# A change to a kernel

A Trainium2 kernel in raw Bass. Each change is traced through the code before it is run; then its result is given, and at the end why.

## The inputs

The reference program's inputs, by name, type and shape:

~~~text
x: float32 [6250, 256]
src: int32 [100000]
dst: int32 [100000]
edge_attr_3: float32 [100000, 3]
L0_gnn_W: float32 [256, 256]
L0_gnn_a_src: float32 [8, 32]
L0_gnn_a_dst: float32 [8, 32]
L0_gnn_edge_W: float32 [256, 3]
L0_gnn_edge_b: float32 [256]
L0_gnn_bias: float32 [256]
L0_mix_w_norm1: float32 [256]
L0_mix_w_qkv: float32 [256, 768]
L0_mix_w_out: float32 [256, 256]
L0_mix_b_out: float32 [256]
L0_mix_w_norm2: float32 [256]
L0_ffn_Wg: float32 [8, 256]
L0_ffn_bg: float32 [8]
L0_ffn_W1: float32 [8, 1024, 256]
L0_ffn_b1: float32 [8, 1024]
L0_ffn_W2: float32 [8, 256, 1024]
L0_ffn_b2: float32 [8, 256]
~~~

## The kernel

This version passes the check below. Parts that the changes do not touch are left out, as marked.

~~~python
from contextlib import ExitStack
import numpy as np
import concourse.bass as bass
from concourse import mybir
ALU = mybir.AluOpType
ACT = mybir.ActivationFunctionType
AX = mybir.AxisListType
F32 = mybir.dt.float32
BF16 = mybir.dt.bfloat16
I32 = mybir.dt.int32
P = 128
D = 256
KC = D // P
HEADS = 8
HD = D // HEADS
N = 6250
NT = 50
NP = NT * P
LAST = N // P
# ... lines 20 to 27 left out
NS = 440
SG = 4
QUAD = 4
TILES = 2 * QUAD
NQ = NS // QUAD
NG = ET // TILES
# ... lines 34 to 37 left out
SUM_BANKS = 8
# ... lines 39 to 42 left out
LN_EPS = 1e-5
# ... lines 44 to 47 left out
RL = RC * P
# ... lines 49 to 58 left out
        self.home, self.at = home, 0
    def take(self, words, dtype=F32):
        lo, self.at = self.at, self.at + words
# ... lines 62 to 80 left out
    def sem(name):
        made.append(ctx.enter_context(nc.semaphore(name)))
        return made[-1]
# ... lines 84 to 115 left out
def pipeline(eng, n, stages, unroll=2, straight=0):
    stages = [(*stage, n)[:3] for stage in stages]
    far, near = (pick(lag for lag, _, _ in stages) for pick in (max, min))
    def turn(T, r, j):
        for lag, fn, tiles in stages:
            t = T - lag if isinstance(T, int) else T + (r - lag)
            if not isinstance(T, int) or 0 <= t < tiles:
                fn(t, (r - lag) % unroll, j + (r - lag) // unroll)
    first = -(-max(far + 4, straight) // unroll) * unroll
    end = min(tiles + min(lag, 0) for lag, _, tiles in stages) // unroll * unroll
    if straight:
        first = min(first, end)
# ... lines 128 to 135 left out
def moments(V, done, stats, mean, half, var):
    m0, m1, v0, v1 = (stats[:, :, j] for j in (1, 4, 2, 5))
    V.tensor_tensor(mean[:], m0, m1, ALU.add)
    V.tensor_tensor(half[:], m0, m1, ALU.subtract)
    done(V.tensor_tensor(var[:], v0, v1, ALU.add))
    V.tensor_scalar(mean[:], mean[:], 0.5, None, ALU.mult)
    done(V.tensor_scalar(half[:], half[:], 0.5, None, ALU.mult))
    done(V.tensor_tensor(half[:], half[:], half[:], ALU.mult))
    done(V.scalar_tensor_tensor(out=var[:], in0=var[:], scalar=1.0 / D, in1=half[:], op0=ALU.mult, op1=ALU.add))
def front(nc, c, io, wall, ms, r1, x_all, hrows, htab, xTtab, xntab, wparts, src, dst_i, attr, first_node, steps,
          block_row, tile_row, dst_in, attr_in, spare, dl, keys):
    with ExitStack() as ctx:
        sb = lambda name, shape, dt=F32: ctx.enter_context(nc.sbuf_tensor(name, shape, dt))
        sem = semaphores(nc, ctx)
        R = 4
        B = NT - 1
# ... lines 152 to 159 left out
        stats = pieces.take(NT * 6).rearrange("p (t n) -> p t n", n=6)
        mean, rstd, half, var = (pieces.take(NT) for _ in range(4))
# ... lines 162 to 183 left out
        var_ready, rstd_ready, ms_ready, r1_ready = sem("var_ready"), sem("rstd_ready"), sem("ms_ready"), sem("r1_ready")
# ... lines 185 to 191 left out
        by_head = lambda ap: ap.rearrange("p (h d) -> p h d", h=HEADS)
# ... lines 193 to 253 left out
        def _(pool):
            G = nc.gpsimd
# ... lines 256 to 260 left out
            G.tensor_scalar(middle, middle, -0.5, None, ALU.add).then_inc(middle_ready, 1)
            pool.wait_ge(var_ready, 1)
            G.tensor_tensor(rstd, half, c.minus_half[:].broadcast_to([P, NT]), ALU.pow).then_inc(rstd_ready, 1)
            pool.wait_ge(ms_ready, 1)
            G.tensor_tensor(r1[:], ms[:], c.minus_half[:].broadcast_to([P, NT]), ALU.pow).then_inc(r1_ready, 1)
# ... lines 266 to 276 left out
        def _(dve):
            V, step = nc.vector, Steps()
            def done(ins):
                ins.then_inc(plan_step, 1)
                dve.wait_ge(plan_step, step.last())
# ... lines 282 to 291 left out
            V.tensor_tensor(ew_parts[:, 2, :], ew_rest, ew_parts[:, 1, :], ALU.subtract).then_inc(ew_ready, 1)
# ... lines 293 to 305 left out
            V.tensor_scalar(half, var, LN_EPS, None, ALU.add).then_inc(var_ready, 1)
# ... lines 307 to 341 left out
            every = lambda ap: ap[:, 0:B].unsqueeze(1).broadcast_to([P, SG, B])
# ... lines 343 to 365 left out
            def normalise(t, s, i):
                if again(t, R):
                    dve.wait_ge(xT_made, t - R + 1)
                    dve.wait_ge(xn_out[s], 16 * i)
                V.tensor_scalar(xn[:, s, :], x_all[:, bass.ds(t, 1)].rearrange("p o n -> p (o n)"),
                                mean[:, bass.ds(t, 1)], rstd[:, bass.ds(t, 1)], ALU.subtract, ALU.mult
                                ).then_inc(xn_ready, 1)
            def keep_rows_here(t, s, i):
                dve.wait_ge(proj_made, t + 1)
                dve.wait_ge(hrow_ready, t + 1)
                V.tensor_copy(rows_of(t), by_head(h_ps[s])[:, :, 0:HW]).then_inc(rows_ready, 1)
# ... lines 377 to 421 left out
        def _(act):
# ... lines 423 to 436 left out
            def copy_h(t, s, i):
# ... lines 438 to 440 left out
                nc.scalar.copy(by_head(hrow[:, s, :]), by_head(h_ps[s])[:, :, 1:HW + 1]).then_inc(hrow_ready, 1)
# ... lines 442 to 447 left out
def keep_rows(nc, act, g, first, mtab, msg, alpha, rows_in, rows_out, collected):
# ... lines 449 to 451 left out
    nc.scalar.copy(alpha[:, (AHEAD + g * TILES) * HEADS:(AHEAD + (g + 1) * TILES) * HEADS].rearrange(
                       "p (k h) -> p k h", k=TILES),
                   msg[:, s, :, :].rearrange("p k (h d) -> p k h d", h=HEADS)[:, :, :, HD]).then_inc(collected, 1)
def project_dense(nc, c, r1, wall, xTtab, qtab, htab, mtab, src, alpha, spare, msg, dst_i, attr, first_node, dl,
                  attr_parts, dlrows, keytab, block_row, bank_plan):
    with ExitStack() as ctx:
        sb = lambda name, shape, dt=F32: ctx.enter_context(nc.sbuf_tensor(name, shape, dt))
        sem = semaphores(nc, ctx)
# ... lines 460 to 466 left out
        scale = sb("scale", [P, 2])
        proj_made, neg_ready, v_ready, exp_ready, qk_ready = (
            sem("proj2_made"), sem("neg_ready"), sem("v_ready"), sem("exp_ready"), sem("qk_ready"))
# ... lines 470 to 475 left out
        after = sb("after", [P, SG])
# ... lines 477 to 482 left out
        ranks = used.take(NS + 1, I32)[0:1]
# ... lines 484 to 493 left out
        def _(sp):
# ... lines 495 to 515 left out
            sp.dma_start(keytab[0:1].rearrange("(o n) -> o n", o=1), c.minus_half[0:1, :]).then_inc(stored, 16)
# ... lines 517 to 533 left out
        def _(dve):
            V, step = nc.vector, Steps()
            def done(ins):
                ins.then_inc(plan_step, 1)
                dve.wait_ge(plan_step, step.last())
            V.memset(v[:, :, :, P:P + 1], 1.0).then_inc(one_ready, 1)
            def negative_part(t, s, i):
                if again(t, 2):
                    dve.wait_ge(exp_ready, t - 1)
                    dve.wait_ge(qk_ready, t - 1)
                V.tensor_copy(scale[:, s % 2:s % 2 + 1], r1[:, bass.ds(t, 1)]).then_inc(scale_ready, 1)
                dve.wait_ge(proj_made, t + 1)
                V.tensor_scalar(neg[:, s % 2, :], qk_ps[s % 2][:], 0.0, None, ALU.min).then_inc(neg_ready, 1)
            def feature_map(t, s, i):
                dve.wait_ge(exp_ready, t + 1)
# ... lines 549 to 590 left out
        def _(pe):
            def project(t, s, i):
                pe.wait_ge(xT_in[s], 16 * (i + 1))
                if again(t, 2):
                    pe.wait_ge(exp_ready, t - 1)
# ... lines 596 to 600 left out
            def sum_kv(t, s, i):
                first, last = (t == 0, t == LAST) if isinstance(t, int) else (False, False)
# ... lines 603 to 613 left out
            pe.wait_ge(exp_ready, NT)
# ... lines 615 to 619 left out
        def _(act):
            def evacuate(t, s, i):
# ... lines 622 to 625 left out
                nc.scalar.activation(v[:, s, :, 0:P], v_ps[s % 2].rearrange("p (c n) -> p c n", c=KC), ACT.Copy,
                                     scale=scale[:, s % 2:s % 2 + 1]).then_inc(v_ready, 1)
# ... lines 628 to 631 left out
                nc.scalar.activation(neg[:, s % 2, :], neg[:, s % 2, :], ACT.Exp, scale=scale[:, s % 2:s % 2 + 1]
                                     ).then_inc(exp_ready, 1)
# ... lines 634 to 640 left out
def mix_weights(nc, c, w_out, mix, ksum):
    with ExitStack() as ctx:
        sb = lambda name, shape, dt=F32: ctx.enter_context(nc.sbuf_tensor(name, shape, dt))
        sem = semaphores(nc, ctx)
        wo, kv, kvT, diag = sb("wo", [P, KC, D]), sb("kv", [P, KC, P]), sb("kvT", [P, KC, P]), sb("diag", [P, KC, P])
        sums = sb("k_sums", [P, KC])
# ... lines 647 to 658 left out
        def _(dve):
            nc.vector.memset(kv[:], 0.0).then_inc(kv_zero, 1)
            nc.vector.tensor_copy(sums[:], kv_ps[:, :, P]).then_inc(sums_ready, 1)
            dve.wait_ge(kv_zero, 1)
            for hd in range(HEADS):
                rows = slice(HD * hd % P, HD * hd % P + HD)
                nc.vector.tensor_copy(kv[rows, HD * hd // P, rows], kv_ps[rows, HD * hd // P, rows]).then_inc(kv_ready, 1)
# ... lines 666 to 689 left out
    _, blocks = nc.values_load_multi_w_load_instructions(block_row[0:1, bass.ds(q * QUAD, QUAD)], engines=[eng],
                                                         min_val=0, max_val=NT - 1,
                                                         skip_runtime_bounds_check_because=PLANNED)
    return blocks
def load_tiles(nc, eng, tile_row, q):
    _, tiles = nc.values_load_multi_w_load_instructions(tile_row[0:1, bass.ds(q * QUAD, QUAD)], engines=[eng],
# ... lines 696 to 700 left out
def spread_turns():
    turns = []
    for q in range(NQ):
        turn = max(q + 1, keep_turn(min(q, NG - 1)))
# ... lines 705 to 709 left out
def plan_banks(V, done, block_row, rows, ranks, plan):
    block, new, keep, before, rank, home = (rows[0:1, n, :] for n in range(6))
# ... lines 712 to 728 left out
        done(V.scalar_tensor_tensor(out=out, in0=keep, scalar=-float(SUM_BANKS), in1=home, op0=ALU.mult, op1=ALU.add))
def load_plan(nc, eng, plan, j, q, most):
    _, values = nc.values_load_multi_w_load_instructions(plan[0:1, j, bass.ds(q * QUAD, QUAD)], engines=[eng],
                                                         min_val=0, max_val=most,
                                                         skip_runtime_bounds_check_because=PLANNED)
# ... lines 734 to 740 left out
def score_edges_and_mix(nc, c, wparts, hrows, htab, mtab, attr_parts, dlrows, src, block_row, tile_row, alpha, s_src, msg, mix,
                        ksum, b_out, qtab, xntab, ytab, ss, keytab, key_rows, cuttab, cut_rows, cut, cuts_within):
    with ExitStack() as ctx:
        sb = lambda name, shape, dt=F32: ctx.enter_context(nc.sbuf_tensor(name, shape, dt))
        sem = semaphores(nc, ctx)
# ... lines 746 to 768 left out
        den, z = sb("den", [P, HEADS]), sb("z", [P, HEADS])
# ... lines 770 to 787 left out
        def _(sp):
# ... lines 789 to 808 left out
            def store_h(t, s, i):
                sp.wait_ge(h_ready, t + 1)
                sp.dma_start(ytab[bass.ds(t * P, P), :], h[:, s, :]).then_inc(h_out[s], 16)
# ... lines 812 to 817 left out
            for s in range(2):
                sp.wait_ge(h_out[s], 16 * len(range(s, NN, 2)))
# ... lines 820 to 878 left out
        def _(act):
            def distances(q):
# ... lines 881 to 883 left out
                nc.scalar.activation(away[:], dl_all[:, q % R, :], ACT.Abs, bias=minus_lane[:]).then_inc(away_ready, 1)
            def matches(q):
# ... lines 886 to 888 left out
                nc.scalar.activation(onehotT[:, q % 2, :, :].rearrange("p k e -> p (k e)"), away[:], ACT.Relu,
                                     bias=c.ones[:, 0:1], scale=-1.0).then_inc(onehotT_ready, 1)
# ... lines 891 to 917 left out
            def spread_s_src(T, s, i):
                for q in range(NQ):
                    if turns[q] == T:
                        tiles = load_tiles(nc, mybir.EngineType.Activation, tile_row, q)
# ... lines 922 to 926 left out
                        for k in range(QUAD):
                            nc.scalar.copy(s_src[:, q % SPREAD, 2 * k:2 * k + 2, :].rearrange("p e h -> p (e h)"),
                                           alpha[:, bass.ds((tiles[k] + AHEAD) * HEADS, 2 * HEADS)]).then_inc(spread, 1)
# ... lines 930 to 953 left out
        def _(dve):
# ... lines 955 to 976 left out
            def close(T, s, i):
                for q in range(NQ):
                    if turns[q] + 2 == T:
# ... lines 980 to 982 left out
                        mine = alpha[:, q * TILES * HEADS:(q + 1) * TILES * HEADS].rearrange("p (k h) -> p k h", k=TILES)
# ... lines 984 to 987 left out
            def normalise_q(t, s, i):
# ... lines 989 to 991 left out
                V.tensor_reduce(den[:], heads(qprod[:]), AX.X, ALU.add).then_inc(q_step, 1)
                dve.wait_ge(q_step, 4 * t + 2)
                V.tensor_scalar(den[:], den[:], ATT_EPS, None, ALU.add).then_inc(q_step, 1)
                dve.wait_ge(q_step, 4 * t + 3)
                V.reciprocal(z[:], den[:]).then_inc(q_step, 1)
# ... lines 997 to 999 left out
                V.tensor_tensor(heads(qz[:, s, :]), heads(q2[:, s, :]),
                                z[:].unsqueeze(2).broadcast_to([P, HEADS, HD]), ALU.mult).then_inc(qz_ready, 1)
# ... lines 1002 to 1020 left out
def softmax_numerators(nc, c, cut, cuts_within, alpha, a, most, ss):
    with ExitStack() as ctx:
        sb = lambda name, shape, dt=F32: ctx.enter_context(nc.sbuf_tensor(name, shape, dt))
        sem = semaphores(nc, ctx)
        top = sb("top", [P, RL])
# ... lines 1026 to 1032 left out
        below_ready, back, exp_ready, ms_ready = sem("below_ready"), sem("turned_back"), sem("num_exp_ready"), sem("ms2_ready")
# ... lines 1034 to 1043 left out
        def _(pe):
            for n, (g0, w) in enumerate(groups):
# ... lines 1046 to 1048 left out
                for t in range(w):
                    last = nc.tensor.transpose(c.ps[n % 4][:, t * P:(t + 1) * P], top[:, (g0 + t) * P:(g0 + t + 1) * P],
# ... lines 1051 to 1056 left out
            for d in range(2):
                pe.wait_ge(ends_ready, d + 1)
                lo = d * P
                nc.tensor.transpose(row_ps[0:1, lo:lo + P], (top[:, RL - 1:RL], most[:, 0:1])[d], c.ident[:]
# ... lines 1061 to 1064 left out
            for n, (g0, w) in enumerate(groups):
                pe.wait_ge(below_ready, n + 1)
                if n >= 4:
                    pe.wait_ge(exp_ready, n - 3)
# ... lines 1069 to 1073 left out
        def _(act):
            def order(n):
                g0, w = groups[n]
                nc.scalar.copy(top[:, g0 * P:(g0 + w) * P].rearrange("p (t h g) -> p t h g", t=w, g=RANGES),
# ... lines 1078 to 1085 left out
            for n, (g0, w) in enumerate(groups):
                act.wait_ge(back, n + 1)
                nc.scalar.activation(by_range[:, g0:g0 + w],
                                     c.ps[n % 4][:, 0:w * P].rearrange("p (t h g) -> p t h g", t=w, g=RANGES),
                                     ACT.Exp, scale=-1.0).then_inc(exp_ready, 1)
        @block.vector
        def _(dve):
            V, step = nc.vector, Steps()
            def done(ins):
                ins.then_inc(step_sem, 1)
                dve.wait_ge(step_sem, step.last())
# ... lines 1097 to 1099 left out
            for n, (g0, w) in enumerate(groups):
                lo, hi = g0 * P, (g0 + w) * P
                dve.wait_ge(copied, n + 1)
                done(V.tensor_tensor_scan(top[:, lo:hi], cut[:, lo:hi], a[:, lo:hi], -FAR if n == 0 else top[:, lo - 1:lo],
# ... lines 1104 to 1112 left out
            done(V.tensor_tensor_scan(top[:], cut[:, 0:RL], a, carry[:, 0:1], ALU.add, ALU.max))
            backward = cut[:, RL:0:-1], top[:, ::-1]
# ... lines 1115 to 1123 left out
            for g0, w in groups:
                part = slice(g0 * P, (g0 + w) * P)
                V.tensor_tensor(a[:, part], most[:, part], a[:, part], ALU.subtract).then_inc(below_ready, 1)
NN = NT - 1
def sum_messages(nc, c, mtab, tile_row, dl, bank_plan, alpha, acc, x, bias, w_norm2, r2, ytab):
    with ExitStack() as ctx:
        sb = lambda name, shape, dt=F32: ctx.enter_context(nc.sbuf_tensor(name, shape, dt))
        sem = semaphores(nc, ctx)
# ... lines 1132 to 1151 left out
        NM = 2 * NN
        @block.sync
        def _(sp):
            sp.dma_start(plan[:], bank_plan).then_inc(plan_in, 16)
            for j, row in enumerate((bias, w_norm2)):
                sp.dma_start(rows_sb[:, j, :], row.rearrange("(o d) -> o d", o=1).broadcast_to([P, D])
                             ).then_inc(setup_in, 16)
            def load_rows(q, s, i):
                tiles = load_tiles(nc, mybir.EngineType.SP, tile_row, q)
                if again(q, R):
                    sp.wait_ge(sums_made, QUAD * (q - R + 1))
                for k in range(QUAD):
                    sp.dma_start(msg[:, s, 2 * k:2 * k + 2, :], mtab[:, bass.ds(tiles[k], 2), :]).then_inc(rows_in[s], 16)
            def load_hx(t, s, i):
                if again(t, 2):
                    sp.wait_ge(y_ready, t - 1)
                for buf, table in ((h, ytab), (x2, x)):
                    sp.dma_start(buf[:, s, :], table[bass.ds(t * P, P), :]).then_inc(hx_in[s], 16)
            def store(t, s, i):
                sp.wait_ge(y_ready, t + 1)
                sp.dma_start(ytab[bass.ds(t * P, P), :], y[:, s, :]).then_inc(y_out[s], 16)
            pipeline(sp, NQ, [(0, load_rows), (0, mix_tile(load_hx), NM), (4, mix_tile(store), NM)], R)
            for s in range(2):
                sp.wait_ge(y_out[s], 16 * len(range(s, NN, 2)))
        @block.gpsimd
        def _(pool):
# ... lines 1178 to 1181 left out
            pipeline(pool, NN, [(0, add_bias)])
        @block.vector
        def _(dve):
            V = nc.vector
            V.memset(blank[:], 0.0).then_inc(zeroed, 1)
            V.memset(acc[:, :, 0:HX], 0.0).then_inc(zeroed, 1)
            def onehots(q, s, i):
                if again(q, R):
                    dve.wait_ge(sums_made, QUAD * (q - R + 1))
                V.tensor_tensor(onehot[:, s, :, :], c.lane16[:].unsqueeze(1).broadcast_to([P, TILES, P]),
                                dl[:, bass.ds(q * QUAD, QUAD), :].rearrange("p n e -> p (n e)").unsqueeze(2).broadcast_to(
                                    [P, TILES, P]), ALU.is_equal).then_inc(onehot_ready, 1)
            def weigh(q, s, i):
                dve.wait_ge(rows_in[s], QUAD * 16 * (i + 1))
                for k in range(2):
                    m = msg[:, s, 4 * k:4 * k + 4, :].rearrange("p e (h d) -> p e h d", h=HEADS)[:, :, :, 0:HD]
                    w = alpha[:, bass.ds((2 * q + k) * 4 * HEADS, 4 * HEADS)].rearrange("p (e h) -> p e h", e=4)
                    V.tensor_tensor(m, m, w.unsqueeze(3).broadcast_to([P, 4, HEADS, HD]), ALU.mult
# ... lines 1200 to 1219 left out
        def _(pe):
# ... lines 1221 to 1223 left out
            def reduce(q, s, i):
                mine = load_plan(nc, mybir.EngineType.PE, plan, 0, q, SUM_BANKS - 1)
                ahead = [(mine[0] + k) & (SUM_BANKS - 1) for k in range(1, QUAD + 1)]
# ... lines 1227 to 1232 left out
                for k in range(QUAD):
# ... lines 1234 to 1236 left out
                    for e in range(2):
                        last = nc.tensor.matmul(bank(mine[k]), onehot[:, s, 2 * k + e, :],
# ... lines 1239 to 1247 left out
        def _(act):
            def copy_weights(q, s, i):
                act.wait_ge(rows_in[s], QUAD * 16 * (i + 1))
                nc.scalar.copy(msg[:, s, :, :].rearrange("p k (h d) -> p k h d", h=HEADS)[:, :, :, HD], alpha[:, bass.ds(q * TILES * HEADS, TILES * HEADS)].rearrange(
                    "p (k h) -> p k h", k=TILES)).then_inc(weights_ready, 1)
            def place(u, b, blk):
                nc.scalar.copy(acc[:, bass.ds(blk, 1), 0:HX].rearrange("p o n -> p (o n)"), bank(b)
                               ).then_inc(placed, 1)
            def place_last(q, s, i):
                full = load_plan(nc, mybir.EngineType.Activation, plan, 2, q, SUM_BANKS - 1)
                blk = load_plan(nc, mybir.EngineType.Activation, plan, 3, q, NT - 1)
                for k in range(QUAD):
# ... lines 1260 to 1263 left out
                    place(u, full[k], blk[k])
# ... lines 1265 to 1270 left out
            act.wait_ge(sums_made, NS)
            act.wait_ge(placed, NS)
            place(NS, b, blk)
EXPERTS = 8
HIDDEN = 1024
HIC = HIDDEN // P
TOPK = 2
MT = (TOPK * N + EXPERTS * (P - 1)) // P
# ... lines 1279 to 1289 stand in the diff
        sem = semaphores(nc, ctx)
        gw, gb = sb("gw", [P, KC, EXPERTS]), sb("gb", [P, EXPERTS])
        late = EXPERTS - 2
        y = w2[:, late:, :, :].rearrange("p e c n -> p (e c n)")[:, 0:2 * PART * D].rearrange(
            "p (s t d) -> p s t d", s=2, t=PART)
        shared = sb("shared7", [P, PART, D])
        den, rec = sb("den7", [P, PART, HEADS]), sb("rec7", [P, PART, HEADS])
        stats = sb("stats7", [P, PART, 6])
        half, var = sb("half7", [P, PART]), sb("var7", [P, PART])
        eps_var, mean, rstd = sb("eps_var7", [P, 2, PART]), sb("mean7", [P, 2, PART]), sb("rstd7", [P, 2, PART])
        nT = sb("nT", [P, 2, 2 * D])
        scores = sb("scores", [P, PART, EXPERTS])
        top, at = sb("top8", [P, PART, 8]), sb("at8", [P, PART, 8], mybir.dt.uint32)
        atf = sb("atf", [P, TOPK, PART])
        gap, one_plus = sb("gap", [P, PART]), sb("one_plus", [P, PART])
        probs = sb("probs", [P, TOPK, PART])
        expert_id, real = sb("expert_id", [P, EXPERTS]), sb("real", [P, 1])
        chosen, weighed = (sb(n, [P, TOPK, PART, EXPERTS]) for n in ("chosen", "weighed"))
        both16, before16 = sb("both16", [P, 2, PART * EXPERTS], BF16), sb("before16", [P, P], BF16)
        ones16 = sb("ones16", [P, P], BF16)
        part_sum, so_far = sb("part_sum", [P, EXPERTS]), sb("so_far", [P, EXPERTS])
        so_far16 = sb("so_far16", [P, 2, EXPERTS], BF16)
        region = sb("region", [P, EXPERTS])
        place, slot_f = sb("place", [P, PART, EXPERTS]), sb("slot_f", [P, TOPK, PART])
        slots = sb("slots", [P, PARTS, TOPK, PART], I32)
# ... lines 1315 to 1318 left out
        passed = shared[0:1, :, :].rearrange("p t d -> p (t d)")[:, 0:MT * EXPERTS].rearrange(
            "p (t e) -> p t e", e=EXPERTS)
        consts_in, numbered, iota_ready = sem("gate_in"), sem("nodes_numbered"), sem("route_iota")
        y_in, x1_out = [sem(f"y7_in{s}") for s in range(2)], [sem(f"x1_out{s}") for s in range(2)]
        pad_out, step_sem, x1_ready = sem("pad_out"), sem("finish_step"), sem("x1_ready")
        var_ready, rstd_ready, normed = sem("var7_ready"), sem("rstd7_ready"), sem("normed")
        turned, nT_ready, gate_made = sem("nT_made"), sem("nT_ready"), sem("gate_made")
        scores_ready, gap_ready, exp_ready = sem("scores_ready"), sem("gap_ready"), sem("exp8_ready")
        both_ready, ranked, slots_ready, ends_ready = (
            sem("both_ready"), sem("ranked"), sem("slots_ready"), sem("ends_ready"))
        counted, total_made = sem("counted8"), sem("total_made")
        scattered, = gather_semaphores(c, 1)
        block = ctx.enter_context(nc.Block())
        nT_ps = [c.ps[b] for b in range(4)]
# ... lines 1333 to 1351 stand in the diff
            load(1)
            sp.dma_start(out[NN * P:NP, :], c.zeros[:]).then_inc(pad_out, 16)
# ... lines 1354 to 1360 stand in the diff
                    sp.dma_start(w1[:, e], w1t[e].rearrange("(c p) n -> p c n", p=P)).then_inc(w1_in, 16)
                    if e < late:
                        sp.dma_start(w2[:, e], w2t[e].rearrange("(c p) n -> p c n", p=P)).then_inc(w2_in, 16)
            sp.wait_ge(normed, NN)
            for s in range(2):
                sp.wait_ge(x1_out[s], 16 * len(range(s, PARTS, 2)))
            for e in range(late, EXPERTS):
                sp.dma_start(w2[:, e], w2t[e].rearrange("(c p) n -> p c n", p=P)).then_inc(w2_in, 16)
# ... lines 1369 to 1374 left out
        def _(pool):
            G = nc.gpsimd
            G.iota(acc[:, 0:NN, XW - 1], [[P, NN]], base=0, channel_multiplier=1,
                   allow_small_or_imprecise_dtypes=True).then_inc(numbered, 1)
            G.iota(expert_id[:], [[1, EXPERTS]], base=0, channel_multiplier=0, allow_small_or_imprecise_dtypes=True)
            G.iota(region[:], [[CAP, EXPERTS]], base=0, channel_multiplier=0, allow_small_or_imprecise_dtypes=True)
            G.iota(real[:], [[0, 1]], base=0, channel_multiplier=1, allow_small_or_imprecise_dtypes=True)
            G.iota(tile_id[:], [[1, MT]], base=0, channel_multiplier=0, allow_small_or_imprecise_dtypes=True)
            G.memset(ones16[:], 1.0).then_inc(iota_ready, 1)
            pool.wait_ge(iota_ready, 1)
            G.affine_select(out=before16[:], in_=ones16[:], compare_op=ALU.is_gt, fill=0.0, base=0,
                            pattern=[[1, P]], channel_multiplier=-1).then_inc(iota_ready, 1)
            pool.wait_ge(numbered, 1)
# ... lines 1388 to 1414 stand in the diff
                    nc.scalar.copy(nT[:, m % 2, 0:width], nT_ps[m % 4][:, 0:width]).then_inc(nT_ready, 1)
            def exponent(n):
                act.wait_ge(gap_ready, n + 1)
                nc.scalar.activation(gap[:], gap[:], ACT.Exp).then_inc(exp_ready, 1)
            for n in range(PARTS + 1):
                if n < PARTS:
                    copy_nT(n)
                if n >= 1:
                    exponent(n - 1)
        @block.tensor
        def _(pe):
            pe.wait_ge(consts_in, 32)
            pe.wait_ge(iota_ready, 2)
            def turn(m):
# ... lines 1429 to 1436 stand in the diff
                        last = nc.tensor.transpose(nT_ps[m % 4][:, lo:lo + P], acc[:, t, j * P:(j + 1) * P], c.ident[:])
                last.then_inc(turned, 1)
            def gate(m):
                n, first = pairs[m]
# ... lines 1441 to 1447 stand in the diff
                                                gw[:, j, :], start=(j == 0), stop=(j == KC - 1))
                last.then_inc(gate_made, 1)
            def rank(n):
# ... lines 1451 to 1464 stand in the diff
                    for m in range(first_pair(n), first_pair(n + 1) + 1):
                        if m < first_pair(n + 1):
                            turn(m)
                        if m > first_pair(n):
                            gate(m - 1)
                if n >= 1:
                    rank(n - 1)
            pe.wait_ge(scores_ready, PARTS)
            pe.wait_ge(counted, PARTS)
            nc.tensor.matmul(total_ps, ones16[:], so_far16[:, PARTS % 2, :], start=True, stop=True
                             ).then_inc(total_made, 1)
        @block.vector
        def _(dve):
            V, step = nc.vector, Steps()
            def done(ins):
# ... lines 1480 to 1561 stand in the diff
            done(V.tensor_copy(end_row[:], ntiles[:]))
            dve.sem_inc(ends_ready, 1)
            done(V.tensor_scalar(count[:], count[:], P - 1.0, None, ALU.add))
            done(V.tensor_copy(ntiles_i[:], count[:]))
            done(V.tensor_single_scalar(ntiles_i[:], ntiles_i[:], 7, ALU.arith_shift_right))
            done(V.tensor_copy(ntiles[:], ntiles_i[:]))
            done(V.tensor_tensor_scan(tend[:], ntiles[:], zero[:, 0:EXPERTS], 0.0, ALU.add, ALU.add))
            done(V.tensor_tensor(tstart[:], tend[:], ntiles[:], ALU.subtract))
            done(V.scalar_tensor_tensor(out=first_row[:], in0=tstart[:], scalar=-float(P), in1=region[0:1, :],
                                        op0=ALU.mult, op1=ALU.add))
            V.tensor_copy(step_row[:, 0:1], first_row[:, 0:1])
            done(V.tensor_tensor(step_row[:, 1:], first_row[:, 1:], first_row[:, 0:EXPERTS - 1], ALU.subtract))
            over = lambda ap: ap.unsqueeze(1).broadcast_to([1, MT, EXPERTS])
            done(V.tensor_tensor(passed, over(tstart[:]), tile_id[:].unsqueeze(2).broadcast_to([1, MT, EXPERTS]),
                                 ALU.is_le))
            done(V.tensor_reduce(expert_f[:], passed, AX.X, ALU.add))
# ... lines 1578 to 1580 left out
            done(V.tensor_reduce(expert_f[:], passed, AX.X, ALU.add))
# ... lines 1582 to 1588 left out
def run_experts(nc, c, xs, out, space, w1, w1_in, w2, w2_in, b1t, b2, expert_row, row_of_tile):
    with ExitStack() as ctx:
        sb = lambda name, shape, dt=F32: ctx.enter_context(nc.sbuf_tensor(name, shape, dt))
        sem = semaphores(nc, ctx)
# ... lines 1593 to 1612 left out
        def _(sp):
            sp.dma_start(bias1[:], b1t).then_inc(bias_in, 16)
            sp.dma_start(bias2.rearrange("p e d -> p (e d)"),
                         b2.rearrange("e d -> (e d)").rearrange("(o n) -> o n", o=1).broadcast_to([P, EXPERTS * D])
# ... lines 1617 to 1725 left out
def build(nc, io):
    with ExitStack() as ctx:
        sb = lambda name, shape, dt=F32: ctx.enter_context(nc.sbuf_tensor(name, shape, dt))
        dram = lambda name, shape, dt=F32: nc.dram_tensor(name, shape, dt, kind="Internal").ap()
# ... lines 1730 to 1736 left out
        c.minus_half = sb("minus_half", [P, 1])
# ... lines 1738 to 1743 left out
        ytab = dram("ytab", [NP, D])
# ... lines 1745 to 1759 left out
        acc = big[:, 0:acc_words].rearrange("p (t n) -> p t n", t=NT)[:, :, 0:XW]
# ... lines 1761 to 1767 left out
        with ExitStack() as edge_ctx:
            sb = lambda name, shape, dt=F32: edge_ctx.enter_context(nc.sbuf_tensor(name, shape, dt))
            wparts = sb("wparts", [P, D], BF16)
            with ExitStack() as dense_ctx:
# ... lines 1772 to 1776 left out
                with nc.sbuf_tensor("x_all", [P, NT, D], F32) as x_all:
                    front(nc, c, io, wall, ms, r1, x_all, hrows, htab, xTtab, xntab, wparts, src, dst_i, attr,
                          first_node, steps, block_row, tile_row, dst_in, attr_in, alpha, dl, cut_words)
                with nc.sbuf_tensor("msg0", [P, RING, TILES, HX], F32) as msg:
                    project_dense(nc, c, r1, wall, xTtab, qtab, htab, mtab, src, alpha, cut_words, msg, dst_i, attr, first_node,
                                  dl, attr_parts, dlrows, keytab, block_row, bank_plan)
            ss, cuts_within = sb("ss", [P, NN]), sb("cuts_within", [P, 1])
            with ExitStack() as gather_ctx:
                gb = lambda name, shape: gather_ctx.enter_context(nc.sbuf_tensor(name, shape, F32))
                msg = gb("msg", [P, RING, TILES, HX])
                mix, ksum = gb("mix", [P, KC, D]), gb("ksum", [P, D])
# ... lines 1788 to 1792 left out
        with (nc.sbuf_tensor("w2", [P, EXPERTS, HIC, D], F32) as w2, nc.semaphore("w1_in") as w1_in,
              nc.semaphore("w2_in") as w2_in, nc.sbuf_tensor("expert_row", [1, MT], I32) as expert_row,
              nc.sbuf_tensor("row_of_tile", [1, MT], I32) as row_of_tile):
# ... lines 1796 to 1836 left out
~~~

## The check

Each version is built for the chip and then run in the instruction-level simulator with its race detector on. The run must end, and the outputs must be finite and agree with the reference within bounds. A version can fail by a data race, a semaphore race, a deadlock, NaN or inf, wrong values, a read of memory that it has not written, or a refusal by the build. The simulator fills memory that was never written with NaN and refuses most reads of bytes that still belong to an earlier tile.

## Change 1, to the kernel above

~~~diff
--- before.py
+++ after.py
@@ -1279,11 +1279,13 @@
 XW = D + EXPERTS + 1
 AW = XW + 1
 assert N + P <= NP
-PART = 7
-PARTS = NN // PART
+SIZES = (3, 6, 8, 8, 8, 8, 8)
+FIRST = (0, 3, 9, 17, 25, 33, 41, 49)
+PART = max(SIZES)
+PARTS = len(SIZES)
 CAP = NT * P
 NO_TILE = EXPERTS * CAP
-assert PARTS * PART == NN
+assert FIRST == tuple(sum(SIZES[:n]) for n in range(PARTS + 1)) and FIRST[-1] == NN
 def finish_and_route(nc, c, acc, ytab, out, gate_w, gate_b, w1t, w1, w1_in, w2t, w2, w2_in, xs, expert_row, row_of_tile):
     with ExitStack() as ctx:
         sb = lambda name, shape, dt=F32: ctx.enter_context(nc.sbuf_tensor(name, shape, dt))
@@ -1333,19 +1335,19 @@
         gate_ps = [c.ps[b][:, 0:PART * EXPERTS] for b in (4, 5)]
         place_ps = [c.ps[b][:, 0:PART * EXPERTS] for b in (6, 7)]
         total_ps = c.ps[4][:, 0:EXPERTS]
-        tiles = lambda n: slice(n * PART, (n + 1) * PART)
+        tiles = lambda n: slice(FIRST[n], FIRST[n + 1])
         by_head = acc[:, 0:NN, 0:HX].rearrange("p t (h d) -> p t h d", h=HEADS)
-        table = lambda ap, n: ap[n * PART * P:(n + 1) * PART * P, :].rearrange("(t p) d -> p t d", p=P)
+        table = lambda ap, n: ap[FIRST[n] * P:FIRST[n + 1] * P, :].rearrange("(t p) d -> p t d", p=P)
         by_expert = lambda ap: ap.rearrange("p (t e) -> p t e", e=EXPERTS)
-        pairs = [(n, i) for n in range(PARTS) for i in range(0, PART, 2)]
-        first_pair = lambda n: n * (len(pairs) // PARTS)
+        pairs = [(n, i) for n in range(PARTS) for i in range(0, SIZES[n], 2)]
+        first_pair = lambda n: sum(1 for m, _ in pairs if m < n)
         @block.sync
         def _(sp):
             def load(n):
                 if n >= 2:
-                    sp.wait_ge(normed, PART * (n - 1))
+                    sp.wait_ge(normed, FIRST[n - 1])
                     sp.wait_ge(x1_out[n % 2], 16 * (n // 2))
-                sp.dma_start(y[:, n % 2, :, :], table(ytab, n)).then_inc(y_in[n % 2], 16)
+                sp.dma_start(y[:, n % 2, 0:SIZES[n], :], table(ytab, n)).then_inc(y_in[n % 2], 16)
             load(0)
             sp.dma_start(gw[:], gate_w.rearrange("(c p) n -> p c n", p=P)).then_inc(consts_in, 16)
             sp.dma_start(gb[:], gate_b.rearrange("(o d) -> o d", o=1).broadcast_to([P, EXPERTS])).then_inc(consts_in, 16)
@@ -1354,7 +1356,7 @@
             sp.dma_start(xs[NO_TILE:NO_TILE + P, :], c.no_node[:]).then_inc(pad_out, 16)
             for n in range(PARTS):
                 sp.wait_ge(x1_ready, n + 1)
-                sp.dma_start(table(out, n), y[:, n % 2, :, :]).then_inc(x1_out[n % 2], 16)
+                sp.dma_start(table(out, n), y[:, n % 2, 0:SIZES[n], :]).then_inc(x1_out[n % 2], 16)
                 if n + 2 < PARTS:
                     load(n + 2)
                 for e in range(EXPERTS * n // PARTS, EXPERTS * (n + 1) // PARTS):
@@ -1388,27 +1390,30 @@
             def root(n):
                 pool.wait_ge(var_ready, n + 1)
                 if n >= 2:
-                    pool.wait_ge(normed, PART * (n - 1))
-                G.tensor_tensor(rstd[:, n % 2, :], eps_var[:, n % 2, :], c.minus_half[:].broadcast_to([P, PART]), ALU.pow
+                    pool.wait_ge(normed, FIRST[n - 1])
+                w = SIZES[n]
+                G.tensor_tensor(rstd[:, n % 2, 0:w], eps_var[:, n % 2, 0:w], c.minus_half[:].broadcast_to([P, w]), ALU.pow
                                 ).then_inc(rstd_ready, 1)
-            for n in range(min(3, PARTS)):
-                root(n)
+            root(0)
+            root(1)
             for n in range(PARTS):
+                if n == 1:
+                    root(2)
+                if 1 <= n < PARTS - 2:
+                    root(n + 2)
                 pool.wait_ge(slots_ready, n + 1)
-                for k in range(PART):
-                    t = n * PART + k
+                for k in range(SIZES[n]):
+                    t = FIRST[n] + k
                     rows = P if t < LAST else LAST_ROWS
                     for j in range(TOPK):
                         G.indirect_dma_start(xs, bass.IndirectOffsetOnAxis(ap=slots[0:rows, n, j, k:k + 1], axis=0),
                                              acc[0:rows, t, :], None).then_inc(scattered, 16)
-                if n + 3 < PARTS:
-                    root(n + 3)
             pool.wait_ge(scattered, 16 * TOPK * NN)
         @block.scalar
         def _(act):
             def copy_nT(n):
                 for m in range(first_pair(n), first_pair(n + 1)):
-                    width = min(2, PART - pairs[m][1]) * D
+                    width = min(2, SIZES[n] - pairs[m][1]) * D
                     act.wait_ge(turned, m + 1)
                     if m >= 2:
                         act.wait_ge(gate_made, m - 1)
@@ -1429,8 +1434,8 @@
                 n, first = pairs[m]
                 if m >= 4:
                     pe.wait_ge(nT_ready, m - 3)
-                for k in range(first, min(first + 2, PART)):
-                    t = n * PART + k
+                for k in range(first, min(first + 2, SIZES[n])):
+                    t = FIRST[n] + k
                     pe.wait_ge(normed, t + 1)
                     for j in range(KC):
                         lo = (k - first) * D + j * P
@@ -1441,7 +1446,7 @@
                 pe.wait_ge(nT_ready, m + 1)
                 if first == 0 and n >= 2:
                     pe.wait_ge(scores_ready, n - 1)
-                for k in range(first, min(first + 2, PART)):
+                for k in range(first, min(first + 2, SIZES[n])):
                     for j in range(KC):
                         lo = (k - first) * D + j * P
                         last = nc.tensor.matmul(gate_ps[n % 2][:, k * EXPERTS:(k + 1) * EXPERTS], nT[:, m % 2, lo:lo + P],
@@ -1451,14 +1456,15 @@
                 pe.wait_ge(both_ready, n + 1)
                 if n >= 2:
                     pe.wait_ge(slots_ready, n - 1)
-                mine = both16[:, n % 2, :]
-                out_ps = place_ps[n % 2]
+                w = SIZES[n]
+                mine = both16[:, n % 2, 0:w * EXPERTS]
+                out_ps = place_ps[n % 2][:, 0:w * EXPERTS]
                 nc.tensor.matmul(out_ps, before16[:], mine, start=True, stop=False, skip_group_check=True)
-                for k in range(1, PART):
-                    nc.tensor.matmul(out_ps[:, k * EXPERTS:], ones16[:], mine[:, 0:(PART - k) * EXPERTS],
+                for k in range(1, w):
+                    nc.tensor.matmul(out_ps[:, k * EXPERTS:], ones16[:], mine[:, 0:(w - k) * EXPERTS],
                                      start=False, stop=False, skip_group_check=True)
                 nc.tensor.matmul(by_expert(out_ps), ones16[:],
-                                 so_far16[:, n % 2, :].unsqueeze(1).broadcast_to([P, PART, EXPERTS]),
+                                 so_far16[:, n % 2, :].unsqueeze(1).broadcast_to([P, w, EXPERTS]),
                                  start=False, stop=True, skip_group_check=True).then_inc(ranked, 1)
             for n in range(PARTS + 1):
                 if n < PARTS:
@@ -1480,82 +1486,89 @@
                 ins.then_inc(step_sem, 1)
                 dve.wait_ge(step_sem, step.last())
             def add_up(n):
-                sums = by_head[:, tiles(n), :, :]
-                done(V.tensor_scalar(den[:], sums[:, :, :, HD], 1e-10, None, ALU.max))
-                done(V.reciprocal(rec[:], den[:]))
-                done(V.tensor_tensor(shared[:].rearrange("p t (h d) -> p t h d", h=HEADS), sums[:, :, :, 0:HD],
-                                     rec[:].unsqueeze(3).broadcast_to([P, PART, HEADS, HD]), ALU.mult))
+                w = SIZES[n]
+                sums, mine = by_head[:, tiles(n), :, :], y[:, n % 2, 0:w, :]
+                done(V.tensor_scalar(den[:, 0:w], sums[:, :, :, HD], 1e-10, None, ALU.max))
+                done(V.reciprocal(rec[:, 0:w], den[:, 0:w]))
+                done(V.tensor_tensor(shared[:, 0:w, :].rearrange("p t (h d) -> p t h d", h=HEADS), sums[:, :, :, 0:HD],
+                                     rec[:, 0:w].unsqueeze(3).broadcast_to([P, w, HEADS, HD]), ALU.mult))
                 dve.wait_ge(y_in[n % 2], 16 * (n // 2 + 1))
-                V.tensor_tensor(y[:, n % 2, :, :], y[:, n % 2, :, :], shared[:], ALU.add).then_inc(x1_ready, 1)
+                V.tensor_tensor(mine, mine, shared[:, 0:w, :], ALU.add).then_inc(x1_ready, 1)
                 dve.wait_ge(x1_ready, n + 1)
-                for k in range(PART):
+                for k in range(w):
                     last = V.bn_stats(stats[:, k, :], y[:, n % 2, k, :])
                 done(last)
-                moments(V, done, stats, mean[:, n % 2, :], half, var)
-                V.tensor_scalar(eps_var[:, n % 2, :], var[:], LN_EPS, None, ALU.add).then_inc(var_ready, 1)
+                moments(V, done, stats[:, 0:w], mean[:, n % 2, 0:w], half[:, 0:w], var[:, 0:w])
+                V.tensor_scalar(eps_var[:, n % 2, 0:w], var[:, 0:w], LN_EPS, None, ALU.add).then_inc(var_ready, 1)
             def normalise(n):
                 dve.wait_ge(rstd_ready, n + 1)
-                for k in range(PART):
-                    V.tensor_scalar(acc[:, n * PART + k, 0:D], y[:, n % 2, k, :], mean[:, n % 2, k:k + 1],
+                for k in range(SIZES[n]):
+                    V.tensor_scalar(acc[:, FIRST[n] + k, 0:D], y[:, n % 2, k, :], mean[:, n % 2, k:k + 1],
                                     rstd[:, n % 2, k:k + 1], ALU.subtract, ALU.mult).then_inc(normed, 1)
             def choose(n):
-                both = by_expert(both16[:, n % 2, :])
+                w = SIZES[n]
+                both = by_expert(both16[:, n % 2, 0:w * EXPERTS])
+                mine, ranks = scores[:, 0:w, :], place[:, 0:w, :]
+                every = lambda ap: ap.unsqueeze(1).broadcast_to([P, w, EXPERTS])
+                each = lambda ap: ap.unsqueeze(2).broadcast_to([P, w, EXPERTS])
                 dve.wait_ge(gate_made, first_pair(n + 1))
-                V.tensor_tensor(scores[:], by_expert(gate_ps[n % 2]), gb[:].unsqueeze(1).broadcast_to([P, PART, EXPERTS]),
-                                ALU.add).then_inc(scores_ready, 1)
+                V.tensor_tensor(mine, by_expert(gate_ps[n % 2][:, 0:w * EXPERTS]), every(gb[:]), ALU.add
+                                ).then_inc(scores_ready, 1)
                 dve.wait_ge(scores_ready, n + 1)
-                for k in range(PART):
+                for k in range(w):
                     last = V.max(top[:, k, :], scores[:, k, :])
                 done(last)
-                for k in range(PART):
+                for k in range(w):
                     last = V.max_index(at[:, k, :], top[:, k, :], scores[:, k, :])
-                V.tensor_tensor(gap[:], top[:, :, 1], top[:, :, 0], ALU.subtract).then_inc(gap_ready, 1)
+                V.tensor_tensor(gap[:, 0:w], top[:, 0:w, 1], top[:, 0:w, 0], ALU.subtract).then_inc(gap_ready, 1)
                 done(last)
-                done(V.tensor_copy(atf[:], at[:, :, 0:TOPK].rearrange("p t j -> p j t")))
+                done(V.tensor_copy(atf[:, :, 0:w], at[:, 0:w, 0:TOPK].rearrange("p t j -> p j t")))
                 for j in range(TOPK):
-                    last = V.tensor_tensor(chosen[:, j, :, :], expert_id[:].unsqueeze(1).broadcast_to([P, PART, EXPERTS]),
-                                           atf[:, j, :].unsqueeze(2).broadcast_to([P, PART, EXPERTS]), ALU.is_equal)
+                    last = V.tensor_tensor(chosen[:, j, 0:w, :], every(expert_id[:]), each(atf[:, j, 0:w]), ALU.is_equal)
                 done(last)
                 if n >= 1:
                     dve.wait_ge(ranked, n)
-                done(V.tensor_tensor(both, chosen[:, 0, :, :], chosen[:, 1, :, :], ALU.add))
+                done(V.tensor_tensor(both, chosen[:, 0, 0:w, :], chosen[:, 1, 0:w, :], ALU.add))
                 if n == PARTS - 1:
-                    done(V.tensor_scalar(both[:, PART - 1, :], both[:, PART - 1, :], real[:], None, ALU.mult))
+                    done(V.tensor_scalar(both[:, w - 1, :], both[:, w - 1, :], real[:], None, ALU.mult))
                 dve.sem_inc(both_ready, 1)
                 done(V.tensor_reduce(part_sum[:], both.rearrange("p t e -> p e t"), AX.X, ALU.add))
                 done(V.tensor_tensor(so_far[:], so_far[:], part_sum[:], ALU.add))
                 V.tensor_copy(so_far16[:, (n + 1) % 2, :], so_far[:]).then_inc(counted, 1)
                 dve.wait_ge(exp_ready, n + 1)
-                done(V.tensor_scalar(one_plus[:], gap[:], 1.0, None, ALU.add))
-                done(V.reciprocal(probs[:, 0, :], one_plus[:]))
-                done(V.tensor_tensor(probs[:, 1, :], probs[:, 0, :], gap[:], ALU.mult))
+                done(V.tensor_scalar(one_plus[:, 0:w], gap[:, 0:w], 1.0, None, ALU.add))
+                done(V.reciprocal(probs[:, 0, 0:w], one_plus[:, 0:w]))
+                done(V.tensor_tensor(probs[:, 1, 0:w], probs[:, 0, 0:w], gap[:, 0:w], ALU.mult))
                 for j in range(TOPK):
-                    last = V.tensor_tensor(weighed[:, j, :, :], chosen[:, j, :, :],
-                                           probs[:, j, :].unsqueeze(2).broadcast_to([P, PART, EXPERTS]), ALU.mult)
+                    last = V.tensor_tensor(weighed[:, j, 0:w, :], chosen[:, j, 0:w, :], each(probs[:, j, 0:w]), ALU.mult)
                 done(last)
-                done(V.tensor_tensor(acc[:, tiles(n), D:D + EXPERTS], weighed[:, 0, :, :], weighed[:, 1, :, :], ALU.add))
+                done(V.tensor_tensor(acc[:, tiles(n), D:D + EXPERTS], weighed[:, 0, 0:w, :], weighed[:, 1, 0:w, :], ALU.add))
                 dve.wait_ge(ranked, n + 1)
-                done(V.tensor_tensor(place[:], by_expert(place_ps[n % 2]),
-                                     region[:].unsqueeze(1).broadcast_to([P, PART, EXPERTS]), ALU.add))
+                done(V.tensor_tensor(ranks, by_expert(place_ps[n % 2][:, 0:w * EXPERTS]), every(region[:]), ALU.add))
                 for j in range(TOPK):
-                    last = V.tensor_tensor(weighed[:, j, :, :], chosen[:, j, :, :], place[:], ALU.mult)
+                    last = V.tensor_tensor(weighed[:, j, 0:w, :], chosen[:, j, 0:w, :], ranks, ALU.mult)
                 done(last)
                 for j in range(TOPK):
-                    last = V.tensor_reduce(slot_f[:, j, :], weighed[:, j, :, :], AX.X, ALU.add)
+                    last = V.tensor_reduce(slot_f[:, j, 0:w], weighed[:, j, 0:w, :], AX.X, ALU.add)
                 done(last)
-                V.tensor_copy(slots[:, n, :, :], slot_f[:]).then_inc(slots_ready, 1)
+                V.tensor_copy(slots[:, n, :, 0:w], slot_f[:, :, 0:w]).then_inc(slots_ready, 1)
             V.memset(so_far[:], 0.0)
             V.memset(so_far16[:], 0.0)
             done(V.memset(zero[:], 0.0))
             dve.wait_ge(iota_ready, 2)
             done(V.tensor_scalar(real[:], real[:], float(LAST_ROWS), None, ALU.is_lt))
-            for n in range(PARTS + 2):
-                if n < PARTS:
-                    add_up(n)
-                if 1 <= n <= PARTS:
-                    normalise(n - 1)
-                if n >= 2:
-                    choose(n - 2)
+            add_up(0)
+            add_up(1)
+            normalise(0)
+            normalise(1)
+            choose(0)
+            add_up(2)
+            for n in range(1, PARTS - 1):
+                if n + 2 < PARTS:
+                    add_up(n + 2)
+                normalise(n + 1)
+                choose(n)
+            choose(PARTS - 1)
             dve.wait_ge(total_made, 1)
             done(V.tensor_copy(count[:], total_ps[0:1, :]))
             done(V.tensor_tensor(ntiles[:], count[:], region[0:1, :], ALU.add))
~~~

### Trace

1. The diff, in order.
   - Constants: `PART` 7 → `max(SIZES)` = 8; `PARTS` = 7; `FIRST` holds the part starts.
   - Tables: `tiles`, `table`, `pairs` and `first_pair` become uneven.
   - Sync: loads and stores of `y` cover `0:SIZES[n]`; the `normed` wait uses `FIRST[n - 1]`.
   - Pool: `root` is narrowed to `w` columns and moved between scatters.
   - Scalar: the width of `copy_nT` uses `SIZES[n]`.
   - Tensor: `turn`, `gate` and `rank` loop over `SIZES[n]`; banks 0 to 7.
   - Vector: `add_up`, `normalise` and `choose` are cut to `0:w`, and the call order changes.

2. Sizes. 3 + 6 + 5·8 = 49 = `NN`, and `FIRST` is (0, 3, 9, 17, 25, 33, 41, 49), so the assertion holds. Does `y` still fit its alias? It takes 2·8·256 = 4096 words; `w2[:, 6:]` has 2·8·256 = 4096. It fits exactly. `MT` = 13516 // 128 = 105, so `passed` takes 840 of the 2048 words of `shared`. Growth elsewhere is about 1.5 KiB per partition, and the total cannot be formed from the printed lines. Gate and place regions are 64 fp32 words, inside a 2 KiB bank.

3. Pairs. Counts are 2, 3, 4, 4, 4, 4, 4, so `first_pair` gives 0, 2, 5, 9, 13, 17, 21, 25. For part 0, pair 1 has `width` 256, and its transposes write one tile, 256 columns. For part 1, pairs 2 to 4 are 512 wide, one full bank. The read of `nT_ps` matches the write in each case. `turn(4)` waits `nT_ready` 1, which frees bank 0; `copy_nT` for m = 4 waits `gate_made` 3, which frees `nT[:, 0]`. Closed.

4. Sync. `load(2)` waits `normed` 3 (part 0 normalised) and `x1_out[0]` 16; `load(3)` waits 9 and `x1_out[1]` 16; `load(6)` waits `FIRST[5]` = 33 and 48. Each count is the end of part n − 2, the last reader of that half of `y`. The late `w2` loads still wait `normed` 49 and all of `x1_out`. No overlap with the larger `y`.

5. Does the new order deadlock? Vector runs add_up 0, 1; normalise 0, 1; choose 0; add_up 2; then add_up 3, normalise 2, choose 1; and so on to normalise 6, choose 5, choose 6. Pool runs root 0, root 1, scatter 0, root 2, root 3, scatter 1, root 4, scatter 2, root 5, scatter 3, root 6.
   - `choose(0)` waits `ranked` 1. PE issues `rank(0)` after part 1's gates, needing `normed` 9; normalise 1 has run. `exp_ready` 1 follows `copy_nT(1)`, also satisfied.
   - `normalise(2)` waits `rstd_ready` 3: root 2 follows `slots_ready` 1, already given, and `var_ready` 3.
   - Middle trip n = 3: `normalise(4)` needs root 4, which waits `var_ready` 5 and `normed` 17, after `slots_ready` 2. All are earlier on Vector.
   - Last: `normalise(6)` needs root 6, issued after `slots_ready` 4 from `choose(3)`. `add_up(6)` and normalise 4 (`normed` 41 ≥ 33) precede it. No cycle.

6. Reuse of halves. `add_up(n + 2)` writes `mean` and `eps_var` half n % 2 after `normalise(n)`, which waited for root n. Root n + 2 waits `normed` `FIRST[n + 1]` before overwriting `rstd`. Part 0's scatter no longer follows a root's `normed` wait on Pool; does it still see the normalised rows? `choose(0)` waits `gate_made` 2, and PE's `turn` waited `normed` for each of those tiles, so `slots_ready` carries that order. Closed.

7. PSUM. The gate of part n ≥ 2 waits `scores_ready` n − 1, and rank n ≥ 2 waits `slots_ready` n − 1, so each bank's Vector reader has finished. The Trainium skill's PSUM page makes the bank the unit that must be guarded, and these waits guard it. In `rank(0)`, `out_ps` is 24 columns: the first matmul starts, k = 1 covers columns 8 to 24, k = 2 covers 16 to 24, and the broadcast has shape [P, 3, 8]. Shapes agree, and Vector reads only those 24.

8. Short parts leave columns of the 8-wide buffers unwritten at first. Who still reads the full width? `den`, `rec`, `shared`, `stats`, `mean`, `half`, `var`, `eps_var`, `rstd`, `scores`, `place`, `chosen`, `weighed`, `slot_f` and `slots` are all cut to `0:w`, or read per k. `top` and `at` are written per k < 3 and read as `0:w`. In the final part, `both[:, w - 1, :]` is index 7, tile 48 = `LAST`, correct for `real`.

9. `gap` remains. It is written by `V.tensor_tensor(gap[:, 0:w], top[:, 0:w, 1], top[:, 0:w, 0], ALU.subtract).then_inc(gap_ready, 1)`. Its other reader is on Scalar, between hunks and untouched: `nc.scalar.activation(gap[:], gap[:], ACT.Exp).then_inc(exp_ready, 1)`. `gap` is `sb("gap", [P, PART])`, now [128, 8]. For n = 0, w = 3, so columns 0 to 2 are written and the activation reads columns 0 to 7. Do any earlier lines write columns 3 to 7 under this name? The printed setup on Vector has memsets of `so_far`, `so_far16` and `zero` only; the printed Pool setup fills other names; and `add_up` does not touch `gap`. No printed line writes them.

10. Does order or masking rescue it? `exponent(0)` waits `gap_ready` 1, given by the three-column write alone, and `choose(1)`'s six-column write comes only after `choose(0)` has waited `exp_ready` 1. So the read of five unwritten columns, 20 bytes per partition, is certain on every schedule. Those results are never used: `one_plus` and `probs` read `gap[:, 0:w]`. The values would therefore stay correct, but the read itself is of memory never written under this name: NaN fill, or bytes of an earlier tensor of the preceding phases. Before the change, `gap` was written whole for all seven columns, so the same activation was sound.

11. Forecast: order, counts, banks and shapes close. The one fault is the full-width `Exp` over `gap` in part 0, reached deterministically before any output from that part's routing. It should appear as a read of unwritten or stale bytes; a NaN report from the same instruction is the less likely wording.

Verdict before the run: it reads memory that it has not written, or goes out of bounds (chance of passing: 6 in 100).

### Result

The version read memory that it had not written, or went out of bounds.

~~~text
RuntimeError: Attempt to read data for sbuf tensor gap (id: 104) accessed memory that's potentially conflicting with
  - xn2 (line 744, 
~~~

## Trying a fix

Steps 9 and 10 of the trace found this fault: the message names `gap`, the buffer `exponent(0)` reads over all eight columns after three were written. The phrase "conflicting with" `xn2`, cut after "line 744", is the stale-bytes case: `xn2` belongs to the earlier `score_edges_and_mix`.

~~~diff
--- before.py
+++ after.py
@@ -1421,5 +1421,6 @@
             def exponent(n):
                 act.wait_ge(gap_ready, n + 1)
-                nc.scalar.activation(gap[:], gap[:], ACT.Exp).then_inc(exp_ready, 1)
+                w = SIZES[n]
+                nc.scalar.activation(gap[:, 0:w], gap[:, 0:w], ACT.Exp).then_inc(exp_ready, 1)
             for n in range(PARTS + 1):
                 if n < PARTS:
~~~

For every part the activation now covers exactly the columns that `choose(n)` wrote before `gap_ready`, and exactly those that `one_plus` and `probs` read after `exp_ready`. No count, order or allocation changes. The other buffers widened to eight are already cut to `0:w` or read per `k`. The remaining risk is a race in the new call order, or a full-width reader on a left-out line, that the first stop hid. Chance of passing: 90 in 100.

The patched version passed the check.

The pass confirms that cutting the activation to `0:w` ends the refused read, and that neither a race nor a left-out full-width reader, the risks the forecast kept open, stopped this run; the patched version was not run on a chip. The patch cures the fault: the read now covers what was written. It adds no wait and gives up no part of the change. Widening the subtract would fall short, since `top` is itself filled only for `k` below `w`.

## Why change 1 failed

The rule is the check's: most reads of bytes that still belong to an earlier tile are refused, this activation's among them, whether or not the results are used. In the passing kernel every part had 7 tiles and the subtract wrote `gap[:]` whole, so `gap_ready` vouched for all that the activation read. In the failing version it vouches for `w` columns only.

On a chip (not run) only the checker's objection applies: ACTIVATE works element by element, and `one_plus` and `probs` read only `gap[:, 0:w]`.

The trace in hindsight. The forecast was right. Steps 9 and 10 decided it. Step 5 has a false count, "normalise 4 (`normed` 41 ≥ 33)": normalise 4 brings `normed` to `FIRST[5]` = 33, and 41 needs normalise 5. Root 6 waits for 33, so the wait is still met. Step 11 left open whether unwritten or stale bytes, or a NaN, would be reported; the message settles on stale bytes. Step 9's "No printed line writes them" could not speak for left-out lines, and the message bears it out. The trace named no second fault, and the patched version, with that one read cut, passed.

To carry over. When equal parts become uneven and buffers take the largest size, list every access to each buffer on all engines, including lines the diff leaves alone, and compare the columns of each read with those written by then. A small part is a danger while no earlier part has filled the columns beyond it, and each half of a double buffer has its own first part.
